# A change to a kernel

A Trainium2 kernel in raw Bass. Each change is traced through the code before it is run; then its result is given, and at the end why.

## The inputs

From the reference program:

~~~python
kernel_name = 'mk_gnn_preln_d2_gnn_r8_e1ab3c'
~~~

The reference program's inputs, by name, type and shape:

~~~text
x: float32 [12500, 32]
src: int32 [200000]
dst: int32 [200000]
edge_attr_16: float32 [200000, 16]
L0_gnn_Wf1: float32 [80, 64]
L0_gnn_bf1: float32 [64]
L0_gnn_Wf2: float32 [64, 64]
L0_gnn_bf2: float32 [64]
L0_gnn_Wn1: float32 [64, 64]
L0_gnn_bn1: float32 [64]
L0_gnn_Wn2: float32 [64, 32]
L0_gnn_bn2: float32 [32]
~~~

## The kernel

This version passes the check below. Parts that the changes do not touch are left out, as marked.

~~~python
from contextlib import ExitStack
import concourse.bass as bass
from concourse import mybir
P = 128
F32 = mybir.dt.float32
BF16 = mybir.dt.bfloat16
I32 = mybir.dt.int32
U32 = mybir.dt.uint32
ALU = mybir.AluOpType
ACT = mybir.ActivationFunctionType
AX = mybir.AxisListType.X
N, D, E, EA, HID = 12500, 32, 200000, 16, 64
NB = -(-N // P)
U = 4
R = 4
NBP = -(-(NB + 1) // (2 * U)) * 2 * U
NG = NBP // U
W = U * R
NI = -(-(-(-E // P) + NB) // W)
J = NI * W
EP = (-(-E // P) + W) * P
NP, NC = 125, E // 125
REC = HID + 3
ACC = HID + 1
FAR = 32768
BIG = float(1 << 22)
JC = J // 4
DA, DB, HC = 13, 8, 800
EA_PARTS = 8
H3 = 3 * D
SW = 4
TW = -(-(-(-E // P)) // W)
RING = 16
RG = 8 * W
NTW = TW
assert NI % 8 == 0 and NTW % 8 == 2 and RG >= NB - 1 + 3 * U
assert E % 125 == 0 and JC <= 512 and J % 4 == 0 and NI % SW == 0 and TW < NI - SW and EP >= TW * W * P and EP // P - W < TW * W
class Chain:
    def __init__(self, eng, sem, tick=None):
        self.eng, self.sem, self.n, self.base, self.tick = eng, sem, 0, 0, tick
    def link(self, ins):
        self.n += 1
        ins.then_inc(self.sem, 1)
        return self.n
    def wait(self, mark=None):
        self.eng.wait_ge(self.sem, self.base + (self.n if mark is None else mark))
        if self.tick is not None:
            self.eng.sem_inc(self.tick, 1)
    def step(self, ins):
        self.link(ins)
        self.wait()
def bcast(ap, n):
    return ap.unsqueeze(2).broadcast_to([ap.shape[0], ap.shape[1], n])
def bcast_mid(ap, n):
    return ap.unsqueeze(1).broadcast_to([ap.shape[0], n, ap.shape[1]])
def build(nc, x, sd, ea, w12_in, w3_in, wf2e_in, wn1_in, bn1_in, wn2_in, bn2_in, out):
    with ExitStack() as ctx:
        def sb(name, shape, dt=F32):
            return ctx.enter_context(nc.sbuf_tensor(name, shape, dt))
        def sem(name):
            return ctx.enter_context(nc.semaphore(name))
        def sems(name, n):
            return [sem(f"{name}{i}") for i in range(n)]
        def dram(name, shape, dt=F32):
            return nc.dram_tensor(name, shape, dt).ap()
        by_d_sd = dram("by_d_sd", [EP, 2], I32)
# ... lines 67 to 77 left out
        before = sb("before", [P, P])
# ... lines 79 to 102 left out
        xs = sb("xs", [P, NBP, D])
        stat = sb("stat", [P, 2, NBP])
# ... lines 105 to 107 left out
        LN_ = NBP * D
        h = ring_flat[:, 0:LN_].rearrange("p (b f) -> p b f", f=D)
        lnt = ring_flat[:, LN_:2 * LN_].rearrange("p (b f) -> p b f", f=D)
# ... lines 111 to 123 left out
        raw = sb("raw", [P, 2, J], I32)
        nat = raw[:, :, :].rearrange("p k j -> p (k j)")[0:NP, 0:2 * NC].rearrange("p (c k) -> p c k", k=2)
# ... lines 126 to 129 left out
        A_, B_ = DA * HC // 2, DB * HC // 2
# ... lines 131 to 137 left out
        blk_i = tmp_flat[0:NP, 0:NC].bitcast(I32)
        digits = tmp_flat[0:NP, NC:2 * NC].bitcast(BF16).rearrange("p (k c) -> p k c", k=2)
# ... lines 140 to 213 left out
        pb = [ctx.enter_context(nc.psum_tensor(f"bank{i}", [P, 512], F32)) for i in range(8)]
        x_in, w_in, nat_in = sem("x_in"), sem("w_in"), sem("nat_in")
        by_d_copied, ea_first, tail_written = sem("by_d_copied"), sem("ea_first"), sem("tail_written")
        tails_set = sem("tails_set")
        consts = sem("consts")
        pool_own, dve_own = sem("pool_own"), sem("dve_own")
        rearranged = sem("rearranged")
        var_ready, std_ready, h_ready = sem("var_ready"), sem("std_ready"), sem("h_ready")
        hs_ready, hsT_ready, hT_ready, tab_ready = sem("hs_ready"), sem("hsT_ready"), sem("hT_ready"), sem("tab_ready")
        t2s_ready, t2_written = sem("t2s_ready"), sems("t2_written", 2)
# ... lines 224 to 230 left out
        first_in, lt_ready, row_ps, row_ready, rows_in = sem("first_in"), sem("lt_ready"), sem("row_ps"), sem("row_ready"), sem("rows_in")
        start_ready = sem("start_ready")
        n_ready, tiles_ready, tend_ready = sem("n_ready"), sem("tiles_ready"), sem("tend_ready")
        ge_ready, sched_ps, sched_read, sched_done = sem("ge_ready"), sem("sched_ps"), sem("sched_read"), sem("sched_done")
        viol_ready, viol_in, flag_ready = sem("viol_ready"), sem("viol_in"), sem("flag_ready")
        fb_ld, fb_sc = sem("fb_ld"), sems("fb_sc", EA // 2 + 1)
        ld_sd, ld_ea, gat, sct = sems("ld_sd", R), sems("ld_ea", R), sems("gat", R), sems("sct", R)
# ... lines 238 to 259 left out
        N_FULL = N // P
        N_TAIL = N - N_FULL * P
        def four(eng, row, j0, top):
            return nc.values_load_multi_w_load_instructions(
                row[0:1, bass.ds(j0, U)], engines=[eng.engine], min_val=0, max_val=top,
                skip_runtime_bounds_check_because="the schedule clamps it to this range")[1]
        def window_of(eng, row, j0, top):
            return nc.values_load_multi_w_load_instructions(
                row[0:1, bass.ds(j0, W)], engines=[eng.engine], min_val=0, max_val=top,
                skip_runtime_bounds_check_because="the schedule clamps it to this range")[1]
        def rounds(eng, body):
            body(0, True, False)
            with eng.Fori(1, NI - 1) as i:
                body(i, False, False)
            body(NI - 1, False, True)
        def rounds_of(eng, n, body):
            body(0, True, False)
            with eng.Fori(1, n - 1) as i:
                body(i, False, False)
            body(n - 1, False, True)
        def span(eng, a, b, body):
            if b - a == 1:
                body(a, False, False)
            else:
                with eng.Fori(a, b) as i:
                    body(i, False, False)
        def ea_part(c):
            n = EP // EA_PARTS
            return tuple(t[:, c * n:(c + 1) * n].rearrange("f (a e) -> f a e", e=n // 16) for t in (by_d_ea, ea))
        @block.sync
        def _(sp):
            sp.dma_start(nat[:, :, :], sd[0:E, :].rearrange("(p c) k -> p c k", p=NP)).then_inc(nat_in, 16)
            sp.dma_start(row_next[0:NP - 1, :], sd[0:E, :].rearrange("(p c) k -> p c k", p=NP)[1:NP, 0, :]).then_inc(nat_in, 16)
            sp.dma_start(xs[:, 0:NB, :], x.rearrange("p (b f) -> p b f", f=D)).then_inc(x_in, 16)
            for to, of in ((w12[:, :, :].rearrange("p u c -> p (u c)"), w12_in), (w3[:, :], w3_in), (wf2e[:, :], wf2e_in), (wn1[:, :], wn1_in),
                           (bn1c[:, :], bn1_in), (wn2[:, :, :].rearrange("p k f -> p (k f)"), wn2_in), (bn2r[:, :], bn2_in)):
                sp.dma_start(to, of).then_inc(w_in, 16)
            sp.dma_start(by_d_sd.rearrange("(p c) f -> p (c f)", p=EP // P), sd.rearrange("(p c) f -> p (c f)", p=EP // P)).then_inc(by_d_copied, 16)
            def store_t2(i, first, last):
                for k in range(2):
                    sp.wait_ge(t2s_ready, i * 2 + k + 1)
                    sp.dma_start(t2_rows[bass.ds((i * 2 + k) * (U * P), U * P), :].rearrange("(u p) f -> p u f", p=P),
                                 t2s[:, k, :, :]).then_inc(t2_written[k], 16)
            rounds_of(sp, NG // 2, store_t2)
            sp.wait_ge(sched_done, 1)
            sp.wait_ge(rearranged, 1)
            sp.wait_ge(by_d_copied, 16)
            sp.wait_ge(ea_first, 16)
            def load_sources(i, m):
                sp.dma_start(sidx[:, m, :, :], by_d_sd[bass.ds(i * (W * P), W * P), :].rearrange("(t p) k -> p t k", p=P)).then_inc(ld_nat[m], 16)
            def load_edges(i, m, first, sources):
                if sources:
                    load_sources(i + 1, (m + 1) % 8)
                for r in range(R):
                    at = four(sp, e0[1], i * W + r * U, EP - W * P)
                    if not first:
                        sp.wait_ge(relu_ready, i * R + r + 1 - R)
                    for u in range(U):
                        sp.dma_start(rec_i[:, r, u, :], by_d_sd[bass.ds(at[u], P), :]).then_inc(ld_sd[r], 16)
                    for u in range(U):
                        sp.dma_start(cmb[H3 + 1:H3 + 1 + EA, r, u, :], by_d_ea[:, bass.ds(at[u], P)]).then_inc(ld_ea[r], 16)
            load_sources(0, 0)
            for k in range(2):
                sp.wait_ge(t2_written[k], 16 * (NG // 2))
            for m in range(8):
                load_edges(m, m, m == 0, True)
            sp.wait_ge(ea_copied, 16 * (EA_PARTS - 1))
            sp.dma_start(records[E:EP - W * P, :], tail_rec[0:EP - W * P - E, :]).then_inc(tail_written, 16)
            sp.dma_start(records[EP - W * P:EP, :].rearrange("(t p) f -> p t f", p=P), bcast_mid(tail_rec[:, :], W)).then_inc(tail_written, 16)
            with sp.Fori(1, NTW // 8) as s:
                for m in range(8):
# ... lines 331 to 337 left out
            def load_records(i, first, last):
                for w in range(SW):
                    at = nc.values_load_multi_w_load_instructions(
                        window[0:1, bass.ds(i * SW + w, 1)], engines=[sp.engine], min_val=0, max_val=EP - W * P,
                        skip_runtime_bounds_check_because="the schedule clamps it to this range")[1][0]
                    if not first:
                        sp.wait_ge(ssum_ready, (i * SW + w + 1) * R - SW * R)
                    sp.dma_start(srec[w], records[bass.ds(at, W * P), :].rearrange("(t p) c -> p t c", p=P)).then_inc(ld_srec[w], 16)
# ... lines 346 to 348 left out
            def load_dst(i, first, windows=SW):
                for w in range(windows):
                    if not first:
                        sp.wait_ge(gh[w], 16 * W * i)
                    sp.dma_start(didx[:, w, :, :], records[bass.ds((i * SW + w) * (W * P), W * P), HID + 1:REC].bitcast(I32)
                                 .rearrange("(t p) c -> p t c", p=P)).then_inc(ld_didx[w], 16)
# ... lines 355 to 358 left out
            sp.wait_ge(all_added, 1)
            sp.dma_start(out[0:N_FULL * P, :].rearrange("(b p) f -> p b f", p=P), xs[:, 0:N_FULL, :]).then_inc(y_out, 16)
            sp.dma_start(out[N_FULL * P:N, :], xs[0:N_TAIL, N_FULL, :]).then_inc(y_out, 16)
            sp.wait_ge(y_out, 32)
            sp.wait_ge(h2_written, 16)
            for k in range(2):
                sp.wait_ge(t2_written[k], 16 * (NG // 2))
        FB_STEPS = 15
        def rearrange_edges(pool):
            sd_cols = sd[0:E, :].rearrange("(p c) k -> p c k", p=NP)
            ea_cols = ea[:, 0:E].rearrange("f (p c) -> p f c", p=NP)
            last_at = pool.to_reg(EA * EP - 1)
            last_row = pool.to_reg(E - 1)
            ea_flat = by_d_ea.rearrange("f (e o) -> (f e) o", o=1)
# ... lines 373 to 380 left out
            def count_below(c):
                cc = Chain(pool, fb_own2, pool_tick)
                cc.base = c * 3
                pool.dma_start(fb_sd, sd_cols[:, bass.ds(c, 1), :].rearrange("p a k -> p (a k)")).then_inc(fb_row_in, 16)
                pool.wait_ge(fb_row_in, 16 * (c + 1))
                pool.sem_inc(pool_tick, 1)
                cc.step(nc.gpsimd.tensor_copy(fb_dst, fb_sd[:, 1:2]))
                cc.step(nc.gpsimd.tensor_scalar(fb_lt[:, :], thr_row[0:NP, :], fb_dst[:, 0:1], None, ALU.is_gt))
                cc.step(nc.gpsimd.tensor_tensor(fb_cum, fb_cum, fb_lt[:, :], ALU.add))
# ... lines 390 to 396 left out
            def prefix_rows(p):
                c = Chain(pool, fb_own3, pool_tick)
                c.base = p
                c.step(nc.gpsimd.tensor_tensor(fb_pT[:, bass.ds(p + 1, 1)], fb_pT[:, bass.ds(p, 1)], fb_cT[:, bass.ds(p, 1)], ALU.add))
# ... lines 401 to 404 left out
            def prefix_blocks(b):
                c = Chain(pool, fb_own4, pool_tick)
                c.base = b
                c.step(nc.gpsimd.tensor_tensor(fb_brow[:, bass.ds(b + 1, 1)], fb_brow[:, bass.ds(b, 1)], fb_trow[:, bass.ds(b, 1)], ALU.add))
# ... lines 409 to 453 left out
        def _(pool):
# ... lines 455 to 477 left out
            pool.dma_start(viol_row[:, :], viol[:, 2:3]).then_inc(viol_in, 16)
            pool.wait_ge(by_d_copied, 16)
            pool.wait_ge(flag_ready, 1)
            unsorted_edges = pool.value_load(flag[0:1, 0:1], min_val=0, max_val=1 << 20)
            with pool.If(unsorted_edges > 0):
                pool.wait_ge(ea_first, 16)
                pool.wait_ge(ea_copied, 16 * (EA_PARTS - 1))
                with nc.allow_non_contiguous_dma(reason="small"):
                    rearrange_edges(pool)
# ... lines 487 to 489 left out
            with nc.allow_non_contiguous_dma(reason="one index of each row"):
                pool.dma_start(first_i[:, :], by_d_sd[0:E, :].rearrange("(p c) k -> p c k", p=NP)[:, 0, 1:2]).then_inc(first_in, 16)
            pool.wait_ge(row_ready, 1)
            nc.gpsimd.indirect_dma_start(
                out=rows, out_offset=None, in_=by_d_sd[0:E, :].rearrange("(p c) k -> p (c k)", p=NP),
                in_offset=bass.IndirectOffsetOnAxis(ap=row_i[:, :].bitcast(U32), axis=0)).then_inc(rows_in, 16)
            for k in range(2):
                pool.wait_ge(t2_written[k], 16 * (NG // 2))
# ... lines 498 to 503 left out
            def gather_t2(s, m, r):
                if r == 0:
                    pool.wait_ge(ld_nat[m], 16 * (s + 1))
                    pool.sem_inc(pool_tick, 1)
                for u in range(U):
                    nc.gpsimd.indirect_dma_start(
                        out=ring[:, m * W + r * U + u, :], out_offset=None, in_=t2_rows,
                        in_offset=bass.IndirectOffsetOnAxis(ap=sidx[:, m, r * U + u, 0:1].bitcast(U32), axis=0)).then_inc(gat[r], 16)
            def scatter_records(i, r):
                pool.wait_ge(pos_ready, i * R + r + 1)
                pool.sem_inc(pool_tick, 1)
                pool.wait_ge(relu_ready, i * R + r + 1)
                pool.sem_inc(pool_tick, 1)
                for u in range(U):
                    nc.gpsimd.indirect_dma_start(
                        out=records, out_offset=bass.IndirectOffsetOnAxis(ap=pos[:, r, u:u + 1].bitcast(U32), axis=0),
                        in_=rec[:, r, u, :], in_offset=None, bounds_check=end, oob_is_err=False).then_inc(sct[r], 16)
            def edges(s, gathers):
                for m in range(8):
                    for r in range(R):
                        m2, r2 = m + (r + 2) // R, (r + 2) % R
                        if m2 < gathers:
                            gather_t2(s + m2 // 8, m2 % 8, r2)
                        scatter_records(s * 8 + m, r)
# ... lines 528 to 553 left out
            def gather_h2(i, first, windows=RING):
                for w in range(windows):
                    k = w % SW
                    pool.wait_ge(ld_didx[k], 16 * (i * (RING // SW) + w // SW + 1))
                    pool.sem_inc(pool_tick, 1)
                    if not first:
                        pool.wait_ge(nsum_ready, R * (i * RING + w - RING + behind))
                        pool.sem_inc(pool_tick, 1)
                    for t in range(W):
                        nc.gpsimd.indirect_dma_start(
                            out=h2g[:, w * W + t, :], out_offset=None, in_=h2_rows,
                            in_offset=bass.IndirectOffsetOnAxis(ap=didx[:, k, t, 1:2].bitcast(U32), axis=0)).then_inc(gh[k], 16)
                    if not (first and w == 0):
                        arrived(i, w - 1)
            def arrived(i, w):
                k, n = w % SW, i * (RING // SW) + w // SW + 1
                pool.wait_ge(gh[k], 16 * W * n)
                pool.sem_inc(gathered, 1)
            gather_h2(0, True)
            with pool.Fori(1, TW // RING) as i:
                gather_h2(i, False)
            gather_h2(TW // RING, False, TW % RING)
            arrived(TW // RING, TW % RING - 1)
        @block.scalar
        def _(act):
            def copy_attributes(c):
                to, of = ea_part(c)
                act.dma_start(to, of).then_inc(ea_first if c == 0 else ea_copied, 16)
            act.wait_ge(nat_in, 32)
            act.wait_ge(x_in, 16)
            act.wait_ge(w_in, 16 * N_W)
            copy_attributes(0)
            act.wait_ge(wf2T_ps, 1)
            nc.scalar.activation(wf2T[:, :], pb[6][0:HID, 0:ACC], ACT.Copy).then_inc(wf2T_ready, 1)
            act.wait_ge(wflow_ps, 1)
            for k in range(2):
                ins = nc.scalar.activation(wflow[:, k, k * HID:(k + 1) * HID], pb[6][0:ACC, 0:HID], ACT.Copy)
            ins.then_inc(wflow_ready, 1)
            act.wait_ge(var_ready, 1)
            nc.scalar.activation(stat[:, 1, :], stat[:, 1, :], ACT.Sqrt).then_inc(std_ready, 1)
            for c in range(1, EA_PARTS):
                copy_attributes(c)
            act.wait_ge(h_ready, 1)
            def stage_h(i, k, first):
                if not first:
                    act.wait_ge(hsT_ready, i * 2 + k - 1)
                    act.sem_inc(act_tick, 1)
                nc.scalar.activation(hs[:, k, :].rearrange("p (u f) -> p u f", u=U), h[:, bass.ds((i * 2 + k) * U, U), :], ACT.Copy).then_inc(hs_ready, 1)
            def tables(i, first, last):
                for k in range(2):
                    act.wait_ge(hsT_ready, i * 2 + k + 1)
                    nc.scalar.activation(hT[:, k, :], pb[k][:, 0:P], ACT.Copy).then_inc(hT_ready, 1)
                if not last:
                    for k in range(2):
                        stage_h(i + 1, k, False)
                for k in range(2):
                    act.wait_ge(tab_ready, i * 2 + k + 1)
                    act.sem_inc(act_tick, 1)
                    if not first:
                        act.wait_ge(t2_written[k], 16 * i)
                        act.sem_inc(act_tick, 1)
                    nc.scalar.activation(t2s[:, k, :, :].rearrange("p u c -> p (u c)"), pb[2 + k][:, :], ACT.Copy).then_inc(t2s_ready, 1)
            for k in range(2):
                stage_h(0, k, True)
            tables(0, True, False)
            nc.scalar.activation(h3[:, :, 0:D], h, ACT.Copy).then_inc(hi_ready, 1)
# ... lines 620 to 626 left out
            def transposed(i, r):
                v = i * R + r + 1
                act.wait_ge(tp_ready, v)
                nc.scalar.activation(oht_h[:, r % 2, :, :].rearrange("p u n -> p (u n)"), oht_ps, ACT.Copy).then_inc(oht_ready, 1)
            def expanded(i, r):
                v = i * R + r + 1
                act.wait_ge(hd_ps, v)
                act.sem_inc(act_tick, 1)
                nc.scalar.activation(cmb[0:H3, r, :, :].rearrange("p u n -> p (u n)"), pb[1][0:H3, :], ACT.Copy).then_inc(cmb_ready, 1)
                act.wait_ge(ohd_ready, v)
                act.sem_inc(act_tick, 1)
                nc.scalar.activation(ohd[:, r % 2, :, :], ohd_h[:, r % 2, :, :], ACT.Copy).then_inc(ohd32_ready, 1)
            def hidden(i, r, first):
                v = i * R + r + 1
                act.wait_ge(pre_ready, v)
                pre = pb[2][:, :].rearrange("p (u c) -> p u c", u=U)
                if not (first and r == 0):
                    act.wait_ge(sum_ready, v - 1)
                nc.scalar.activation(rf[:, :, 0:HID], pre[:, :, 0:HID], ACT.Relu)
                if not first:
                    act.wait_ge(sct[r], 16 * U * i)
                    act.sem_inc(act_tick, 1)
                nc.scalar.copy(rec[:, r, :, HID + 1:REC].bitcast(I32), rec_i[:, r, :, :])
                nc.scalar.activation(rec[:, r, :, 0:HID], pre[:, :, HID:P], ACT.Relu).then_inc(relu_ready, 1)
            def edges(i, first, last):
                for r in range(R):
                    hidden(i, r, first)
                    if r < R - 1:
                        transposed(i, r + 1)
                        expanded(i, r + 1)
                    elif not last:
                        transposed(i + 1, 0)
                        expanded(i + 1, 0)
# ... lines 660 to 662 left out
            def record_indices(i, first, last):
                for w in range(SW):
                    act.wait_ge(ld_srec[w], 16 * (i + 1))
                    act.sem_inc(act_tick, 1)
                    for r in range(R):
                        j0 = (i * SW + w) * W + r * U
                        at = four(act, e0[0], j0, W - 1)
                        for u in range(U):
                            ins = nc.scalar.copy(pairs[:, bass.ds(j0 + u, 1), :].rearrange("p a k -> p (a k)"),
                                                 srec[w][:, bass.ds(at[u], 1), HID + 1:REC].bitcast(I32).rearrange("p a k -> p (a k)"))
                        ins.then_inc(pair_ready, 1)
            rounds_of(act, NI // SW, record_indices)
            def nodes(i, first, last):
                for k in range(2):
                    act.wait_ge(accT_ps, i * 2 + k + 1)
                    nc.scalar.activation(accT[:, k, :], pb[k][0:ACC, :], ACT.Copy).then_inc(accT_ready, 1)
                act.wait_ge(node_ps, i + 1)
                nc.scalar.activation(nodeT, pb[2][:, :], ACT.Relu, bias=bn1c[:, :]).then_inc(node_ready, 1)
            rounds_of(act, NG // 2, nodes)
            act.wait_ge(var2_ready, 1)
            nc.scalar.activation(stat[:, 1, :], stat[:, 1, :], ACT.Sqrt).then_inc(std2_ready, 1)
        @block.tensor
        def _(pe):
            def histogram(m):
                pe.wait_ge(hot_ready, m + 1)
                for g in range(HC // 8):
                    ins = nc.tensor.matmul(pb[7][0:DA * 8, 0:DB * 8], hot_a[m][:, g, :, :].rearrange("p a k -> p (a k)"), hot_b[m][:, :, g * 8:(g + 1) * 8],
                                           start=m == 0 and g == 0, stop=m == 1 and g == HC // 8 - 1)
                ins.then_inc(hist_ps, 1)
# ... lines 692 to 697 left out
            def transpose_h(i, k):
                pe.wait_ge(hs_ready, i * 2 + k + 1)
                nc.tensor.transpose(pb[k][:, 0:P], hs[:, k, :], ident[:, :]).then_inc(hsT_ready, 1)
            def tables(i, first, last):
                for k in range(2):
                    if not first:
                        pe.wait_ge(t2s_ready, i * 2 + k - 1)
                        pe.sem_inc(pe_tick, 1)
                    pe.wait_ge(hT_ready, i * 2 + k + 1)
                    for u in range(U):
                        ins = nc.tensor.matmul(pb[2 + k][:, u * P:(u + 1) * P], hT[:, k, :], w12[:, u, :], start=True, stop=True)
                    ins.then_inc(tab_ready, 1)
                if not last:
                    for k in range(2):
                        transpose_h(i + 1, k)
            def tile_counts(k):
                n = 1 - k
                pe.wait_ge(tiles_ready, n + 1)
                nc.tensor.matmul(pb[7][0:NB, 482:483], upto[0:NB, 0:NB], tile_col[:, 3:4], start=True, stop=True).then_inc(tend_ready, 1)
            def schedule(k, c):
                n = 1 - k
                w = n * (J // JC) + c
                if c == 0:
                    pe.wait_ge(ge_ready, n + 1)
                if w > 0:
                    pe.wait_ge(sched_read, w)
                cols = ge[:, c * JC:(c + 1) * JC]
                nc.tensor.matmul(pb[6][:, 0:JC], c128[:, :], cols, start=True, stop=True)
                nc.tensor.matmul(pb[7][0:1, HCOL:HCOL + JC], slack_h[:, k:k + 1], cols, start=True, stop=True).then_inc(sched_ps, 1)
            pe.wait_ge(lt_ready, 1)
            nc.tensor.matmul(pb[7][0:NB + 1, 484:485], lt[:, :], ones[0:NP, 0:1], start=True, stop=True).then_inc(row_ps, 1)
# ... lines 729 to 764 left out
            def transposes(i, r):
                v = i * R + r + 1
                pe.wait_ge(ohd_ready, v)
                pe.sem_inc(pe_tick, 1)
                for u in range(U):
                    ins = nc.tensor.transpose(oht_ps[:, u * P:(u + 1) * P], ohd_h[:, r % 2, u, :], ident_h[:, :])
                ins.then_inc(tp_ready, 1)
            def expand(i, r, very_first=False):
                v = i * R + r + 1
                at = four(pe, blk[1], i * W + r * U, NB)
                if not very_first:
                    pe.wait_ge(cmb_ready, v - 1)
                    pe.sem_inc(pe_tick, 1)
                pe.wait_ge(oht_ready, v)
                pe.sem_inc(pe_tick, 1)
                for u in range(U):
                    ins = nc.tensor.matmul(pb[1][0:H3, u * P:(u + 1) * P], h3[:, bass.ds(at[u], 1), :].rearrange("p a c -> p (a c)"), oht_h[:, r % 2, u, :],
                                           start=True, stop=True)
                ins.then_inc(hd_ps, 1)
# ... lines 784 to 811 left out
            def sums(i, r, first):
                v = i * R + r + 1
                if not (first and r == 0):
                    pe.wait_ge(acc_done, v - 1)
                    pe.sem_inc(pe_tick, 1)
                pe.wait_ge(relu_ready, v)
                pe.sem_inc(pe_tick, 1)
                pe.wait_ge(ohd32_ready, v)
                for u in range(U):
                    ins = nc.tensor.matmul(pb[3][:, u * ACC:(u + 1) * ACC], ohd[:, r % 2, u, :], rf[:, u, :], start=True, stop=True)
                ins.then_inc(sum_ready, 1)
# ... lines 823 to 862 left out
            def transpose_sums(i, k, first):
                if not first:
                    pe.wait_ge(accT_ready, i * 2 + k - 1)
                    pe.sem_inc(pe_tick, 1)
                pe.wait_ge(accs_ready, i * 2 + k + 1)
                for u in range(U):
                    ins = nc.tensor.transpose(pb[k][0:ACC, u * P:(u + 1) * P], accs[:, k, u, :], ident[:, :])
                ins.then_inc(accT_ps, 1)
# ... lines 871 to 888 left out
                                           wn2[:, :, :].rearrange("p k f -> p (k f)"), start=True, stop=True)
                ins.then_inc(outp_ps, 1)
            for k in range(2):
                transpose_sums(0, k, True)
            rounds_of(pe, NG // 2, nodes)
            pe.wait_ge(slots_ready, 1)
            def sum_neighbours(i, first, last):
                for w in range(SW):
                    at = window_of(pe, ring_slot, (i * SW + w) * W, RING * W - 1)
                    need = pe.value_load(window[0:1, bass.ds(i * SW + w, 1)], min_val=1, max_val=TW)
                    pe.wait_ge(gathered, need)
                    pe.sem_inc(pe_tick, 1)
                    for r in range(R):
                        v = (i * SW + w) * R + r + 1
                        pe.wait_ge(noh_ready, v)
                        pe.sem_inc(pe_tick, 1)
                        for u in range(U):
                            ins = nc.tensor.matmul(s_bank[r][:, u * D:(u + 1) * D], s_oh[r][:, u, :],
                                                   h2g[:, bass.ds(at[r * U + u], 1), :].rearrange("p a f -> p (a f)"), start=True, stop=True)
                        ins.then_inc(nsum_ready, 1)
            rounds_of(pe, NI // SW, sum_neighbours)
        @block.vector
        def _(dve):
            own = Chain(dve, dve_own)
            def centre(links, src, cols, lnt, split=None, second=False):
                mean = stat[:, 0, cols]
                if not second:
                    links.step(nc.vector.reduce_sum(mean, src[:, cols, :], axis=AX))
                    links.step(nc.vector.tensor_scalar(mean, mean, 1.0 / D, None, ALU.mult))
                    links.step(nc.vector.tensor_tensor(h[:, cols, :], src[:, cols, :], bcast(mean, D), ALU.subtract))
                    if split:
                        return
                links.step(nc.vector.tensor_tensor(lnt[:, cols, :], h[:, cols, :], h[:, cols, :], ALU.mult))
                links.step(nc.vector.reduce_sum(stat[:, 1, cols], lnt[:, cols, :], axis=AX))
            def scale_relu(std_sem):
                dve.wait_ge(std_sem, 1)
                own.step(nc.vector.reciprocal(stat[:, 0, :], stat[:, 1, :]))
                own.step(nc.vector.tensor_tensor(h[:, :, :], h[:, :, :], bcast(stat[:, 0, :], D), ALU.mult))
                return nc.vector.tensor_scalar(h[:, :, :], h[:, :, :], 0.0, None, ALU.max)
            dve.wait_ge(consts, 1)
            own.link(nc.vector.tensor_scalar(same_i[:, :, :], same_i[:, :, :], 7, None, ALU.bitwise_and))
            own.link(nc.vector.tensor_scalar(pick_i[:, :, :], pick_i[:, :, :], 3, None, ALU.arith_shift_right))
            own.wait()
            nc.vector.tensor_scalar(same[:, :, :], same_i[:, :, :], 0.0, None, ALU.is_equal)
            nc.vector.tensor_scalar(pick[:, :, :], pick_i[:, :, :], 0.0, None, ALU.is_equal)
            dve.wait_ge(nat_in, 32)
            own.step(nc.vector.tensor_scalar(blk_i, nat[:, :, 1], 7, None, ALU.arith_shift_right))
            own.step(nc.vector.tensor_copy(nblk, blk_i))
            own.link(nc.vector.memset(row_nextf[:, :], float(FAR)))
            own.step(nc.vector.tensor_scalar(row_nexti[0:NP - 1, :], row_next[0:NP - 1, 1:2], 7, None, ALU.arith_shift_right))
            own.step(nc.vector.tensor_copy(row_nextf[0:NP - 1, :], row_nexti[0:NP - 1, :]))
            own.step(nc.vector.tensor_tensor(later[:, 0:NC - 1], nblk[:, 1:NC], nblk[:, 0:NC - 1], ALU.is_lt))
            own.step(nc.vector.reduce_sum(viol[:, 0:1], later[:, 0:NC - 1], axis=AX))
            own.step(nc.vector.tensor_tensor(viol[:, 1:2], row_nextf[:, :], nblk[:, NC - 1:NC], ALU.is_lt))
            nc.vector.tensor_tensor(viol[:, 2:3], viol[:, 0:1], viol[:, 1:2], ALU.add).then_inc(viol_ready, 1)
            dve.wait_ge(viol_ready, 1)
            own.step(nc.vector.tensor_scalar(blk_i, nat[:, :, 0], 10, None, ALU.arith_shift_right))
            own.step(nc.vector.tensor_copy(digits[:, 0, :], blk_i))
            own.step(nc.vector.tensor_scalar(blk_i, nat[:, :, 0], 7, 7, ALU.arith_shift_right, ALU.bitwise_and))
            own.step(nc.vector.tensor_copy(digits[:, 1, :], blk_i))
            dve.wait_ge(x_in, 16)
            dve.wait_ge(tails_set, 1)
            centre(own, xs, slice(0, NBP), lnt, 3)
            dve.wait_ge(viol_in, 16)
            own.step(nc.vector.reduce_sum(flag_f[:, :], viol_row[:, :], axis=AX))
            nc.vector.tensor_copy(flag[:, :], flag_f[:, :]).then_inc(flag_ready, 1)
            centre(own, xs, slice(0, NBP), lnt, 3, True)
            nc.vector.tensor_scalar(stat[:, 1, :], stat[:, 1, :], 1.0 / D, 1e-5, ALU.mult, ALU.add).then_inc(var_ready, 1)
            dve.wait_ge(first_in, 16)
            own.step(nc.vector.tensor_copy(first_f[:, :], first_i[:, :]))
            nc.vector.tensor_scalar(lt[:, :], thr_row[0:NP, :], first_f[:, 0:1], None, ALU.is_gt).then_inc(lt_ready, 1)
            scale_relu(std_ready).then_inc(h_ready, 1)
            dve.wait_ge(row_ps, 1)
            own.step(nc.vector.tensor_scalar(row_f[:, :], pb[7][0:NB + 1, 484:485], -1.0, 0.0, ALU.add, ALU.max))
            nc.vector.tensor_copy(row_i[:, :], row_f[:, :]).then_inc(row_ready, 1)
            def digit_one_hots(m):
                cols = slice(m * HC, (m + 1) * HC)
                for a in range(DA):
                    nc.vector.tensor_scalar(hot_a[m][:, :, a, :], digits[:, 0, cols].rearrange("p (g k) -> p g k", k=8), float(a), None, ALU.is_equal)
                for b in range(DB):
                    ins = nc.vector.tensor_scalar(hot_b[m][:, b, :], digits[:, 1, cols], float(b), None, ALU.is_equal)
                ins.then_inc(hot_ready, 1)
            digit_one_hots(0)
            digit_one_hots(1)
            dve.wait_ge(hot_ready, 2)
            dve.wait_ge(hi_ready, 1)
            nc.vector.tensor_tensor(ln_tmp, h, h3[:, :, 0:D], ALU.subtract).then_inc(r1_ready, 1)
            dve.wait_ge(rows_in, 16)
            own.step(nc.vector.tensor_scalar(junk_d[0:NB + 1, :], rows.rearrange("p (c k) -> p c k", k=2)[:, :, 1], thr_col[:, 0:1], 0.0, ALU.is_lt, ALU.add,
                                             accum_out=in_row[:, :]))
            nc.vector.scalar_tensor_tensor(start_col[:, :], row_f[:, :], float(NC), in_row[:, :], op0=ALU.mult, op1=ALU.add).then_inc(start_ready, 1)
            dve.wait_ge(start_ready, 1)
            for n, k in enumerate((1, 0)):
                if k == 1:
                    dve.wait_ge(n_ready, 1)
                    own.link(nc.vector.tensor_copy(edge_col[:, 0:1], start_col[0:NB, :]))
                    own.step(nc.vector.tensor_copy(edge_col[:, 1:2], pb[7][0:NB, 481:482]))
                else:
                    dve.wait_ge(hist_ps, 2)
                    own.step(nc.vector.tensor_tensor(hprod[:, :, :], hist, same[:, :, :], ALU.mult))
                    own.step(nc.vector.reduce_sum(hsum[:, :], hprod[:, :, :], axis=AX))
                    nc.vector.tensor_tensor(hexp[:, :, :], pick[:, :, :], bcast_mid(hsum[:, :], DA), ALU.mult).then_inc(hexp_ready, 1)
                    dve.wait_ge(ncol_ps, 1)
                    nc.vector.tensor_copy(ncol[:, :], pb[7][0:NB, 483:484]).then_inc(ncol_ready, 1)
# ... lines 993 to 998 left out
                own.step(nc.vector.tensor_copy(edge_coli[:, :], edge_col[:, 0:3]))
                own.step(nc.vector.tensor_scalar(edge_coli[:, :], edge_coli[:, :], 7, None, ALU.arith_shift_right))
                own.step(nc.vector.tensor_copy(tile_col[:, 0:3], edge_coli[:, :]))
                own.step(nc.vector.tensor_tensor(tile_col[:, 3:4], tile_col[:, 2:3], tile_col[:, 0:1], ALU.subtract))
                nc.vector.tensor_tensor(tile_col[:, 3:4], tile_col[:, 3:4], edge_col[:, 3:4], ALU.mult).then_inc(tiles_ready, 1)
                dve.wait_ge(tiles_ready, n + 1)
                own.step(nc.vector.tensor_tensor(slack[:, k:k + 1], tile_col[:, 1:2], tile_col[:, 0:1], ALU.subtract))
                own.step(nc.vector.tensor_tensor(slack[:, k:k + 1], slack[:, k:k + 1], tile_col[:, 3:4], ALU.subtract))
                own.link(nc.vector.tensor_scalar(slack_h[:, k:k + 1], slack[:, k:k + 1], float(P), None, ALU.mult))
                dve.wait_ge(tend_ready, n + 1)
                own.step(nc.vector.tensor_copy(tend[:, k:k + 1], pb[7][0:NB, 482:483]))
                nc.vector.tensor_scalar(ge[:, :], jrow[:, :], tend[:, k:k + 1], None, ALU.is_ge).then_inc(ge_ready, 1)
                for c in range(J // JC):
                    dve.wait_ge(sched_ps, n * (J // JC) + c + 1)
                    s = slice(c * JC, (c + 1) * JC)
                    nc.vector.tensor_copy(base_row[k][:, s], pb[6][:, 0:JC])
                    nc.vector.tensor_scalar(blk[k][:, s], pb[6][0:1, 0:JC], 1.0 / P, None, ALU.mult)
                    nc.vector.tensor_copy(e0f[:, s], pb[7][0:1, HCOL:HCOL + JC]).then_inc(sched_read, 1)
                dve.wait_ge(sched_read, (n + 1) * (J // JC))
                own.step(nc.vector.scalar_tensor_tensor(e0f[:, :], jrow[0:1, :], float(P), e0f[:, :], op0=ALU.mult, op1=ALU.add))
                top = float(EP - W * P)
                if k == 1:
                    own.step(nc.vector.tensor_scalar(e0[k][:, :], e0f[:, :], top, None, ALU.min))
                    nc.vector.tensor_scalar(gs_row, e0[k][:, :], 7, RG - 1, ALU.arith_shift_right, ALU.bitwise_and).then_inc(gs_ready, 1)
                    dve.sem_inc(sched_done, 1)
                else:
# ... lines 1025 to 1027 left out
                    own.link(nc.vector.tensor_copy(window[:, :], first_))
                    own.step(nc.vector.tensor_tensor(steps[:, :, 1:W], steps[:, :, 1:W], bcast(first_, W - 1), ALU.subtract))
                    own.step(nc.vector.tensor_scalar(steps[:, :, 0:1], steps[:, :, 0:1], 0.0, None, ALU.mult))
                    nc.vector.tensor_scalar(e0[k][:, :], e0f[:, :], 1.0 / P, None, ALU.mult).then_inc(sched_done, 1)
            dve.wait_ge(sched_done, 2)
            dve.wait_ge(mid_ready, 1)
            nc.vector.tensor_tensor(ln_tmp, ln_tmp, h3[:, :, D:2 * D], ALU.subtract).then_inc(r2_ready, 1)
            chain = Chain(dve, dve_d)
            q = pb[4][:, 0:(U + 1) * NB].rearrange("p (u b) -> p u b", b=NB)
            def small_of(r):
                return [small[:, r % 2, m, :] for m in range(7)]
            def dst_row(i, r):
                dloc = small_of(r)[0]
                dve.wait_ge(ld_sd[r], 16 * U * (i + 1))
                floats = chain.link(nc.vector.tensor_copy(sdf[:, r % 2, :, :], rec_i[:, r, :, :]))
                blocks = chain.link(nc.vector.tensor_scalar(sblk[:, r % 2, :], rec_i[:, r, :, 0], 7, None, ALU.arith_shift_right))
                chain.wait(floats)
                row = chain.link(nc.vector.tensor_tensor(dloc, sdf[:, r % 2, :, 1], base_row[1][:, bass.ds(i * W + r * U, U)], ALU.subtract))
                return row
            def dst_one_hot(r, row):
                dloc, clamp, valid, key, off, skey, _ = small_of(r)
                chain.wait(row)
                for u in range(U):
                    ins = nc.vector.tensor_scalar(ohd_h[:, r % 2, u, :], iota_h[:, :], dloc[:, u:u + 1], None, ALU.is_equal)
                ins.then_inc(ohd_ready, 1)
                clamped = chain.link(nc.vector.tensor_scalar(clamp, dloc, 0.0, float(P - 1), ALU.max, ALU.min))
                chain.link(nc.vector.tensor_scalar(skey, sblk[:, r % 2, :], 1.0, None, ALU.add))
                return clamped
            def src_one_hot(r, clamped):
                dloc, clamp, valid, key, off, skey, _ = small_of(r)
                chain.wait(clamped)
                chain.step(nc.vector.tensor_tensor(valid, clamp, dloc, ALU.is_equal))
                keyed = chain.link(nc.vector.tensor_tensor(key, skey, valid, ALU.mult))
                chain.link(nc.vector.tensor_scalar(off, valid, -BIG, BIG, ALU.mult, ALU.add))
                chain.wait(keyed)
                nc.vector.tensor_tensor(ohs[:, r % 2, :, :], bcast_mid(iota_blk1[:, :], U), bcast(key, NB), ALU.is_equal).then_inc(ohs_ready, 1)
            def add_step(dst, at, src, width, u):
                to = dst[:, bass.ds(at[u], 1), :].rearrange("p a c -> p (a c)")
                return nc.vector.tensor_tensor(to, to, src[:, u * width:(u + 1) * width], ALU.add)
# ... lines 1067 to 1100 left out
            def edges(i, first, last):
                chain.n, chain.base = FRONT, i * per
                for r in range(R):
                    positions(i, r, first)
                    ahead = (i, r + 2) if r < R - 2 else None if last else (i + 1, r + 2 - R)
                    add_and_prepare(i, r, first, ahead)
                assert last or chain.n == FRONT + per, (chain.n, FRONT, per)
            for r in range(2):
                src_one_hot(r, dst_one_hot(r, dst_row(0, r)))
            FRONT = chain.n
# ... lines 1111 to 1116 left out
            AHEAD = R - 1
            def src_rows(i, w):
                cols = bass.ds((i * SW + w) * W, W)
                dve.wait_ge(pair_ready, (i * SW + w + 1) * R)
                dve.sem_inc(dve_tick, 1)
                return schain.link(nc.vector.tensor_tensor(pairs[:, cols, 0], pairs[:, cols, 0], base_row[0][:, cols], ALU.subtract))
            def src_row_one_hot(i, w, r, u):
                col = bass.ds((i * SW + w) * W + r * U + u, 1)
                ins = nc.vector.tensor_scalar(s_oh[r][:, u, :], iota128[:, :], pairs[:, col, 0], None, ALU.is_equal)
                if u == DVE_HOT[-1]:
                    ins.then_inc(soh_ready, 1)
# ... lines 1128 to 1166 left out
            own.step(nc.vector.tensor_copy(window[:, :], window_f[:, :]))
            nc.vector.tensor_scalar(ring_slot, ring_slot, RING * W - 1, None, ALU.bitwise_and).then_inc(slots_ready, 1)
            def stage_sums(i, k, first):
                if not first:
                    dve.wait_ge(accT_ps, i * 2 + k - 1)
                    dve.sem_inc(dve_tick, 1)
                nc.vector.tensor_copy(accs[:, k, :, :], acc[:, bass.ds((i * 2 + k) * U, U), :]).then_inc(accs_ready, 1)
# ... lines 1174 to 1179 left out
            def centre_x1(i):
                nchain.n, nchain.base = 0, i * 5
                dve.wait_ge(x1_done, (i + 1) * 2)
                dve.sem_inc(dve_tick, 1)
                centre(nchain, xs, bass.ds(i * 2 * U, 2 * U), lnt)
                assert nchain.n == 5
            def nodes(i, first, last):
                if not last:
                    for k in range(2):
                        stage_sums(i + 1, k, False)
                if not first:
                    centre_x1(i - 1)
                dve.wait_ge(outp_ps, i + 1)
                dve.sem_inc(dve_tick, 1)
                for k in range(2):
                    to = xs[:, bass.ds((i * 2 + k) * U, U), :]
                    nc.vector.tensor_tensor(to, to, pb[5][:, 0:U * 2 * D].rearrange("p (u k f) -> p u k f", u=U, k=2)[:, :, k, :], ALU.add).then_inc(x1_done, 1)
            rounds_of(dve, NG // 2, nodes)
            centre_x1(NG // 2 - 1)
            nc.vector.tensor_scalar(stat[:, 1, :], stat[:, 1, :], 1.0 / D, 1e-5, ALU.mult, ALU.add).then_inc(var2_ready, 1)
            scale_relu(std2_ready).then_inc(h2_ready, 1)
            gchain = Chain(dve, dve_g)
            dve.wait_ge(h2_ready, 1)
            def neighbour_one_hot(i, w, r, u):
                col = bass.ds((i * SW + w) * W + r * U + u, 1)
                ins = nc.vector.tensor_tensor(s_oh[r][:, u, :], iota128[:, :], pairs[:, col, 0].broadcast_to([P, P]), ALU.is_equal)
                if u == U - 1:
                    ins.then_inc(noh_ready, 1)
# ... lines 1208 to 1230 left out
N_W = 7
HCOL = 64
DVE_HOT, POOL_HOT = (0, 2), (1, 3)
def kernel(**inputs):
# ... lines 1235 to 1239 left out
    first, second, edge = w["Wf1"][0:D], w["Wf1"][D:2 * D], w["Wf1"][2 * D:2 * D + EA]
# ... lines 1241 to 1250 left out
    sd = np.zeros((EP, 2), inputs["src"].dtype)
# ... lines 1252 to 1260 left out
    for name, a in laid.items():
        a = np.ascontiguousarray(a)
        arrays[f"in_{name}"] = a
        args.append(nc.dram_tensor(f"in_{name}", a.shape, mybir.dt.from_np(a.dtype), kind="ExternalInput").ap())
    args.append(nc.dram_tensor("out_x", (N, D), F32, kind="ExternalOutput").ap())
# ... lines 1266 to 1269 left out
~~~

## The check

Each version is built for the chip and then run in the instruction-level simulator with its race detector on. The run must end, and the outputs must be finite and agree with the reference within bounds. A version can fail by a data race, a semaphore race, a deadlock, NaN or inf, wrong values, a read of memory that it has not written, or a refusal by the build. The simulator fills memory that was never written with NaN and refuses most reads of bytes that still belong to an earlier tile.

## Change 1, to the kernel above

~~~diff
--- before.py
+++ after.py
@@ -290,11 +290,9 @@
         def _(sp):
             sp.dma_start(nat[:, :, :], sd[0:E, :].rearrange("(p c) k -> p c k", p=NP)).then_inc(nat_in, 16)
             sp.dma_start(row_next[0:NP - 1, :], sd[0:E, :].rearrange("(p c) k -> p c k", p=NP)[1:NP, 0, :]).then_inc(nat_in, 16)
-            sp.dma_start(xs[:, 0:NB, :], x.rearrange("p (b f) -> p b f", f=D)).then_inc(x_in, 16)
             for to, of in ((w12[:, :, :].rearrange("p u c -> p (u c)"), w12_in), (w3[:, :], w3_in), (wf2e[:, :], wf2e_in), (wn1[:, :], wn1_in),
                            (bn1c[:, :], bn1_in), (wn2[:, :, :].rearrange("p k f -> p (k f)"), wn2_in), (bn2r[:, :], bn2_in)):
                 sp.dma_start(to, of).then_inc(w_in, 16)
-            sp.dma_start(by_d_sd.rearrange("(p c) f -> p (c f)", p=EP // P), sd.rearrange("(p c) f -> p (c f)", p=EP // P)).then_inc(by_d_copied, 16)
             def store_t2(i, first, last):
                 for k in range(2):
                     sp.wait_ge(t2s_ready, i * 2 + k + 1)
@@ -579,6 +577,8 @@
             def copy_attributes(c):
                 to, of = ea_part(c)
                 act.dma_start(to, of).then_inc(ea_first if c == 0 else ea_copied, 16)
+            act.dma_start(xs[:, 0:NB, :], x.rearrange("p (b f) -> p b f", f=D)).then_inc(x_in, 16)
+            act.dma_start(by_d_sd.rearrange("(p c) f -> p (c f)", p=EP // P), sd.rearrange("(p c) f -> p (c f)", p=EP // P)).then_inc(by_d_copied, 16)
             act.wait_ge(nat_in, 32)
             act.wait_ge(x_in, 16)
             act.wait_ge(w_in, 16 * N_W)
@@ -589,10 +589,11 @@
             for k in range(2):
                 ins = nc.scalar.activation(wflow[:, k, k * HID:(k + 1) * HID], pb[6][0:ACC, 0:HID], ACT.Copy)
             ins.then_inc(wflow_ready, 1)
+            act.wait_ge(flag_ready, 1)
+            for c in range(1, EA_PARTS):
+                copy_attributes(c)
             act.wait_ge(var_ready, 1)
             nc.scalar.activation(stat[:, 1, :], stat[:, 1, :], ACT.Sqrt).then_inc(std_ready, 1)
-            for c in range(1, EA_PARTS):
-                copy_attributes(c)
             act.wait_ge(h_ready, 1)
             def stage_h(i, k, first):
                 if not first:
@@ -910,14 +911,15 @@
         @block.vector
         def _(dve):
             own = Chain(dve, dve_own)
-            def centre(links, src, cols, lnt, split=None, second=False):
+            def centre(links, src, cols, lnt):
+                mean_of(links, src, cols)
+                spread_of(links, src, cols, lnt)
+            def mean_of(links, src, cols):
                 mean = stat[:, 0, cols]
-                if not second:
-                    links.step(nc.vector.reduce_sum(mean, src[:, cols, :], axis=AX))
-                    links.step(nc.vector.tensor_scalar(mean, mean, 1.0 / D, None, ALU.mult))
-                    links.step(nc.vector.tensor_tensor(h[:, cols, :], src[:, cols, :], bcast(mean, D), ALU.subtract))
-                    if split:
-                        return
+                links.step(nc.vector.reduce_sum(mean, src[:, cols, :], axis=AX))
+                links.step(nc.vector.tensor_scalar(mean, mean, 1.0 / D, None, ALU.mult))
+            def spread_of(links, src, cols, lnt):
+                links.step(nc.vector.tensor_tensor(h[:, cols, :], src[:, cols, :], bcast(stat[:, 0, cols], D), ALU.subtract))
                 links.step(nc.vector.tensor_tensor(lnt[:, cols, :], h[:, cols, :], h[:, cols, :], ALU.mult))
                 links.step(nc.vector.reduce_sum(stat[:, 1, cols], lnt[:, cols, :], axis=AX))
             def scale_relu(std_sem):
@@ -942,22 +944,22 @@
             own.step(nc.vector.tensor_tensor(viol[:, 1:2], row_nextf[:, :], nblk[:, NC - 1:NC], ALU.is_lt))
             nc.vector.tensor_tensor(viol[:, 2:3], viol[:, 0:1], viol[:, 1:2], ALU.add).then_inc(viol_ready, 1)
             dve.wait_ge(viol_ready, 1)
-            own.step(nc.vector.tensor_scalar(blk_i, nat[:, :, 0], 10, None, ALU.arith_shift_right))
-            own.step(nc.vector.tensor_copy(digits[:, 0, :], blk_i))
-            own.step(nc.vector.tensor_scalar(blk_i, nat[:, :, 0], 7, 7, ALU.arith_shift_right, ALU.bitwise_and))
-            own.step(nc.vector.tensor_copy(digits[:, 1, :], blk_i))
             dve.wait_ge(x_in, 16)
             dve.wait_ge(tails_set, 1)
-            centre(own, xs, slice(0, NBP), lnt, 3)
+            mean_of(own, xs, slice(0, NBP))
             dve.wait_ge(viol_in, 16)
             own.step(nc.vector.reduce_sum(flag_f[:, :], viol_row[:, :], axis=AX))
             nc.vector.tensor_copy(flag[:, :], flag_f[:, :]).then_inc(flag_ready, 1)
-            centre(own, xs, slice(0, NBP), lnt, 3, True)
+            spread_of(own, xs, slice(0, NBP), lnt)
             nc.vector.tensor_scalar(stat[:, 1, :], stat[:, 1, :], 1.0 / D, 1e-5, ALU.mult, ALU.add).then_inc(var_ready, 1)
             dve.wait_ge(first_in, 16)
             own.step(nc.vector.tensor_copy(first_f[:, :], first_i[:, :]))
             nc.vector.tensor_scalar(lt[:, :], thr_row[0:NP, :], first_f[:, 0:1], None, ALU.is_gt).then_inc(lt_ready, 1)
             scale_relu(std_ready).then_inc(h_ready, 1)
+            own.step(nc.vector.tensor_scalar(blk_i, nat[:, :, 0], 10, None, ALU.arith_shift_right))
+            own.step(nc.vector.tensor_copy(digits[:, 0, :], blk_i))
+            own.step(nc.vector.tensor_scalar(blk_i, nat[:, :, 0], 7, 7, ALU.arith_shift_right, ALU.bitwise_and))
+            own.step(nc.vector.tensor_copy(digits[:, 1, :], blk_i))
             dve.wait_ge(row_ps, 1)
             own.step(nc.vector.tensor_scalar(row_f[:, :], pb[7][0:NB + 1, 484:485], -1.0, 0.0, ALU.add, ALU.max))
             nc.vector.tensor_copy(row_i[:, :], row_f[:, :]).then_inc(row_ready, 1)
~~~

### Trace

1. The diff, hunk by hunk.
 - Sync queue: the load of `xs[:, 0:NB, :]` (`x_in`) and the copy of `sd` into `by_d_sd` (`by_d_copied`) leave.
 - Scalar queue, top: both are issued there, before `act.wait_ge(nat_in, 32)`.
 - Scalar queue, later: `act.wait_ge(flag_ready, 1)` is new. The seven copies c = 1..7 (`ea_copied`) move before the `var_ready` wait and the Sqrt.
 - Vector, helpers: `centre` splits into `mean_of` (sum, scale) and `spread_of` (subtract into `h`, square into `lnt`, sum into `stat[:, 1]`).
 - Vector, body: four steps on `blk_i` and `digits`, reading `nat`, move from behind `viol_ready` to behind `h_ready`. The subtract into `h` now follows the `flag_ready` increment.

2. The two moved DMAs. Does any waiter depend on the issuing queue? `x_in` is met by one DMA, 16; its waiters are `act.wait_ge(x_in, 16)` and `dve.wait_ge(x_in, 16)`. `by_d_copied` is also one DMA; its waiters are sync and Pool, each for 16. The Trainium skill's DMA page says that scalar and sync DMAs run on the same engines and that only the full count means the data has landed. Every printed reader uses the full count: Pool's `first_i` load and indirect `rows` load follow `pool.wait_ge(by_d_copied, 16)`, and sync waits for it before `load_sources`. The sources are kernel inputs. No order between DMAs on one queue is needed. Closed.

3. Does the scalar engine wait for something behind its own DMAs? The two starts precede all its waits, so `x_in` cannot be stuck behind one. `nat_in` reaches 32 from two sync DMAs, and `w_in` reaches 16 * 7 = 112 from the seven sync loads. Closed by that issue order.

4. Can the new `flag_ready` wait close a cycle? The flag needs, on Vector: `consts`, `nat_in`, `viol_ready` (its own), `x_in`, `tails_set` and `viol_in`.
 - `viol_in` is Pool's `pool.dma_start(viol_row[:, :], viol[:, 2:3])`, which stands before Pool's own waits for `by_d_copied` and `flag_ready`. Pool's lines before it are partly left out and the diff leaves them alone.
 - Nothing printed on that path waits for `ea_copied`, `std_ready` or `var_ready`. The scalar engine has already given `wf2T_ready` and `wflow_ready`.
 - Within the If, Pool waits for `ea_copied` at 16 * 7, after the flag. The scalar engine passes the flag and issues all seven, so the count is reached.
 - Then `var_ready` comes from Vector, which after `flag_ready` waits for no scalar signal before it. Sqrt gives `std_ready`, which `scale_relu` takes.
 No cycle in the printed lines.

5. Are the semaphores still single-valued? `ea_first` gets one DMA. `ea_copied` gets seven, and both printed waiters ask for the total of 112. `flag_ready` has one increment, to 1, and now a second waiter; neither clears it. Closed by the totals.

6. The split of the layer norm. `mean_of` makes two `links.step`, `spread_of` three: five in all. `centre_x1` sets `nchain.base = i * 5` and asserts `nchain.n == 5`, which holds. For i = 0 the waits are 1..5, for i = 1 they are 6..10, and for the last, i = 12 (NBP = 104, NG = 26, 13 trips), 61..65. The later calls `centre(nchain, xs, bass.ds(...), lnt)` have four arguments, as the new signature has.

7. Does the mean survive until `spread_of`? Between them Vector writes only `flag_f` and `flag`. The scalar engine touches `stat[:, 1, :]` only after `var_ready`, which follows. Each step waits for its own increment; the Trainium skill's Vector page names the semaphore as one of the things that remove a stale same-engine read after write. The printed `own` waits use the static running count; five links change place but the totals agree before the body's loops.

8. `digits` come later. Who reads them? `digit_one_hots(0)` and `(1)` do, after `row_ready`. The last `own.step(nc.vector.tensor_copy(digits[:, 1, :], blk_i))` waits for its completion before `dve.wait_ge(row_ps, 1)`. Between the two uses of `blk_i`, each write waits for the copy before it. Data flow is right.

9. Is `nat` still intact at the later read? `nat` is a view of `raw`, columns 0..3199 of 3328 (J = 1664). Other views of `raw` are left out. The likely overlay is `rows`, 2 * NC = 3200 words per row, filled by Pool after `pool.wait_ge(row_ready, 1)`. `row_ready` comes from the `row_i` copy, which Vector issues after all four digit steps have completed. The printed order covers that case. The later `base_row` and `e0` writes are on Vector, after `digits`. The writes to `pairs` by the scalar engine follow the schedule.

10. Is `blk_i` or `digits` still free at the later time? They are `tmp_flat[0:NP, 0:3200]`. `digits` were live across `h_ready` before the change too, so a buffer that others write in that interval could not share their half. Only `blk_i`, the first 1600 words, has a new live time, alongside the scalar engine's `hs`, `hT` and `t2s`, which start at `h_ready`. `ln_tmp` is written by Vector after `dve.wait_ge(hot_ready, 2)`, so it is ordered whichever bytes it has. Could `lt` share those words? PE reads it for `row_ps` while `blk_i` may be written. The declarations of `hs`, `lt` and `tmp_flat` are left out; nothing printed shows such an overlay.

11. The fallback under the If starts after `flag_ready` and may now overlap the digit steps. Its `fb_` buffers are left out. An overlap with `nat` or `blk_i` would race only if the edges are unsorted; neither the overlay nor the branch taken is visible.

12. `h` and `lnt`: `spread_of` writes them on Vector before `var_ready`; the scalar engine reads `h` only after `h_ready`, which `scale_relu`'s last instruction gives. The digit steps write neither. Operands of the moved instructions are unchanged, so their legality is untouched.

13. Weighing. No printed line gives a cycle, a wrong count or a read before its write. The riskiest new access is the late read of `nat` with the late write of `blk_i`; the row path is closed by `row_ready` being incremented after the digit steps. What remains is an unseen overlay of `raw` or of the first words of `tmp_flat`. The forecast is that the version passes, with a data race as the alternative.

Verdict before the run: it passes the check (chance of passing: 80 in 100).

### Result

The version passed the check. It also gave the right result on a Trainium2 chip.

## Why change 1 passed

A near version failed with a data race:

~~~text
RaceCondition: Single-core race (core 0)
READ(raw) without proper synchronization with prior op WRITE(raw) that updates rows_in to 16, but this READ only waited on rows_in >= 0. The prior op is SDMA packets on SWDGE queue 0 (qPoolDynamic) engines 0,1,2,3,4,5,6,7,8,9,10 (#2 on engine 0).
Prior Instruction I-5021 :  PL DMACopy out=[dt.int32@raw_set:[[3328, 99], [1, 3200]]] in=[dt.int32@by_d_sd_set:[[3200, 125], [1, 3200]], dt.uint32@row_i_set:[[1, 99], [1, 1]], R[Pool_last_index_5019]] queue=qPoolDynamic mode=Copy oob_is_err=True cce_op=AluOpType.bypass single_packet=False ant_dge_precooked=False  update:S[rows_in]+=16
[cut]
~~~

From that version to this one:

~~~diff
--- before.py
+++ after.py
@@ -956,12 +956,12 @@
             own.step(nc.vector.tensor_copy(first_f[:, :], first_i[:, :]))
             nc.vector.tensor_scalar(lt[:, :], thr_row[0:NP, :], first_f[:, 0:1], None, ALU.is_gt).then_inc(lt_ready, 1)
+            scale_relu(std_ready).then_inc(h_ready, 1)
             own.step(nc.vector.tensor_scalar(blk_i, nat[:, :, 0], 10, None, ALU.arith_shift_right))
             own.step(nc.vector.tensor_copy(digits[:, 0, :], blk_i))
+            own.step(nc.vector.tensor_scalar(blk_i, nat[:, :, 0], 7, 7, ALU.arith_shift_right, ALU.bitwise_and))
+            own.step(nc.vector.tensor_copy(digits[:, 1, :], blk_i))
             dve.wait_ge(row_ps, 1)
             own.step(nc.vector.tensor_scalar(row_f[:, :], pb[7][0:NB + 1, 484:485], -1.0, 0.0, ALU.add, ALU.max))
             nc.vector.tensor_copy(row_i[:, :], row_f[:, :]).then_inc(row_ready, 1)
-            scale_relu(std_ready).then_inc(h_ready, 1)
-            own.step(nc.vector.tensor_scalar(blk_i, nat[:, :, 0], 7, 7, ALU.arith_shift_right, ALU.bitwise_and))
-            own.step(nc.vector.tensor_copy(digits[:, 1, :], blk_i))
             def digit_one_hots(m):
                 cols = slice(m * HC, (m + 1) * HC)
~~~

The delicate place is the late read of `nat`. `nat` is a view of `raw`, and the near version's message shows Pool's `row_i`-indexed load writing `raw` as well: 99 partitions, 3200 int32 each. That is the `rows` load, issued after `pool.wait_ge(row_ready, 1)`.

In the passing version all four digit steps precede the `row_i` copy that increments `row_ready`. Each goes through `own.step`, which waits for the instruction's own increment. Both reads of `nat[:, :, 0]` have therefore finished before Pool can start overwriting `raw`.

The near version left the second extraction, `nc.vector.tensor_scalar(blk_i, nat[:, :, 0], 7, 7, ...)`, behind the `row_ready` increment. Pool could then write `raw` while Vector still had to read it, and Vector's `dve.wait_ge(rows_in, 16)` comes only later. The message fits: a READ of `raw` that waited only on `rows_in >= 0` after the write that raises `rows_in` to 16. The reading instruction is cut from the message; it is likely this extraction, the only `raw` reader the diff moves across `row_ready`.

The deciding rule comes from the code and the message: every read of `nat` must complete before the signal that releases the `rows` load into the same bytes. In the kernel before the change, the digit steps stood before `flag_ready`, still earlier.

The trace in hindsight. Step 9 decided it: it picked `rows` as the likely overlay of `nat` and closed it because `row_ready` is incremented after the digit steps. The overlay was a guess there, since the declarations are left out; the message confirms it with `raw` at row stride 3328 and 3200 elements on 99 partitions.

The recounts agree: J = 104 * 16 = 1664, 2J = 3328, 2 * NC = 3200, NG = 26, 13 trips, final waits 61..65, `ea_copied` 16 * 7 = 112.

Step 4 rests partly on left-out Pool lines, and step 10 on unseen layouts of `tmp_flat`, `hs` and `lt`. The pass settles these for the checked run. Step 11's doubt about the fallback stays open: no printed line shows whether that branch was taken.

To carry over. When reads of a buffer view are moved later, find every other view of the same memory and check that the moved reads complete before the signal that lets another engine or a DMA overwrite it.
